# A change to a kernel

A Trainium2 kernel in raw Bass for eight cores. Each change is traced through the code before it is run; then its result is given, and at the end why.

## The inputs

From the reference program:

~~~python
kernel_name = 'mk_recurrent_d1_jaxref_2048_3717c6'
~~~

The reference program's inputs, by name, type and shape, before any split over the cores:

~~~text
L0_attn_x: float32 [4, 4096, 2048]
L0_attn_nu_log: float32 [256]
L0_attn_theta_log: float32 [256]
L0_attn_B_re: float32 [256, 2048]
L0_attn_B_im: float32 [256, 2048]
L0_attn_C_re: float32 [2048, 256]
L0_attn_C_im: float32 [2048, 256]
L0_attn_D: float32 [2048]
L0_ffn_w_router: float32 [2048]
L0_ffn_b_router: float32 []
L0_ffn_norm1_w: float32 [2048]
L0_ffn_wv: float32 [2048, 2048]
L0_ffn_bv: float32 [2048]
L0_ffn_wo: float32 [2048, 2048]
L0_ffn_norm2_w: float32 [2048]
L0_ffn_w_gate: float32 [2048, 5632]
L0_ffn_w_up: float32 [2048, 5632]
L0_ffn_w_down: float32 [5632, 2048]
~~~

## The kernel

This version passes the check below. Parts that the changes do not touch are left out, as marked.

~~~python
import numpy as np
import contextlib
import concourse.bass as bass
import concourse.mybir as mybir
from concourse.bass_utils import run_bass_kernel_spmd
F32 = mybir.dt.float32
BF16 = mybir.dt.bfloat16
U8 = mybir.dt.uint8
AL = mybir.AluOpType
AF = mybir.ActivationFunctionType
D = 2048
NK = 16
T = 2048
TS = 1024
NSUB = 2
FFC = 44
NG = 2
NR = 5
NWT = 32 + 2 * FFC + 3 * NK
L = 512
NCH = T // L
INV_D = float(np.float32(1.0 / D))
TWOPI = float(np.float32(2 * np.pi))
PI = float(np.pi)
C_NU, C_TH, C_MAG, C_COS, C_SIN = 0, 2, 4, 6, 8
C_S1, C_S2 = 10, 12
C_SW = 14
C_GR, C_GIM = 16, 18
C_BS = 20
C_T1, C_GAM = 24, 26
C_WR, C_WI = 28, 30
STARTS = [5, 8, 10, 12, 14, 16, 19, 21]
def stream_tile(w):
    if w < 64:
        return w % 32
    return 32 + (w - 64) % (NWT - 32)
def w_p3(s, e):
    return 32 * s + e
def w_p4(s, d):
    return 32 * s + NK + d
def w_p5(s, j):
    return 64 + (NWT - 32) * s + 2 * j
def w_p6(s, d):
    return 64 + (NWT - 32) * s + 2 * FFC + 3 * d
def unit_bank(u):
    return [0, 1, 2, 3, 6, 4, 5][u % 7] if u < 32 else (u - 32) % 6
def unit_ahead(u):
    return max(w for w in range(u) if unit_bank(w) == unit_bank(u))
DVE_CAST = [2, 5, 8, 11, 14]
NCA = NK - len(DVE_CAST)
def act_casts(k):
    return k + 1 - dve_casts(k)
def dve_casts(k):
    return len([t for t in DVE_CAST if t <= k])
def gu_pair(s, n):
    return n % 3 if s == 0 else (n + 2) % 4
def dn_bank(d):
    return 4 if d % 2 == 0 else 0
def xh_no(s, d):
    if s == 0:
        return d if d < 8 else None
    return None if 4 <= d < 10 else 8 + d if d < 4 else 2 + d
def hsq_no(s, d):
    return NK + NK * s + d
def st_tiles(e):
    return [] if e < 3 or e > 12 else [e - 3] if e < 7 else [2 * e - 10, 2 * e - 9]
NB_TILES = [0, 3, 3, 3, 4, 1, 2, 5, 3, 3, 5]
def nb_tiles(j):
    return range(sum(NB_TILES[:j]), sum(NB_TILES[:j + 1]))
R_START = 24
def u_units(c):
    return 2 * c
def build_nc():
    nc = bass.Bass("TRN2", target_bir_lowering=False)
    xT = nc.dram_tensor("xT", [D, T], F32, kind="ExternalInput")
    xNB = nc.dram_tensor("xNB", [D, T], F32, kind="ExternalInput")
    xTok = nc.dram_tensor("xTok", [TS, D], F32, kind="ExternalInput")
    xNBTok = nc.dram_tensor("xNBTok", [T, D], F32, kind="ExternalInput")
    wst = nc.dram_tensor("wst", [NWT, 128, 2048], F32, kind="ExternalInput")
    Bcat = nc.dram_tensor("Bcat", [128, NK * 512], F32, kind="ExternalInput")
    vparams = nc.dram_tensor("vparams", [128, 64], F32, kind="ExternalInput")
    router_w = nc.dram_tensor("router_w", [128, 16], F32, kind="ExternalInput")
    lru_in = nc.dram_tensor("lru_in", [128, 4], F32, kind="ExternalInput")
    brouter = nc.dram_tensor("brouter", [128, 1], F32, kind="ExternalInput")
    cmask = nc.dram_tensor("cmask", [128, 1], F32, kind="ExternalInput")
    out_d = nc.dram_tensor("out", [D, T], F32, kind="ExternalOutput")
    hsp = nc.dram_tensor("hspill", [D, T], F32)
    rowsp = nc.dram_tensor("rowspill", [3, TS], F32)
    nbrow = nc.dram_tensor("nbrow", [2 * NCH, L], F32)
    m_bc = nc.alloc_sbuf_tensor("m_bc", [128, T], F32)
    r_bc = nc.alloc_sbuf_tensor("r_bc", [128, T], F32)
    rr1_bc = nc.alloc_sbuf_tensor("rr1_bc", [128, T], F32)
    mask_bc = nc.alloc_sbuf_tensor("mask_bc", [128, T], U8)
    Hbf = nc.alloc_sbuf_tensor("Hbf", [128, 4 * T], BF16)
    vp = nc.alloc_sbuf_tensor("vp", [128, 64], F32)
    small = nc.alloc_sbuf_tensor("small", [128, 32], F32)
    ones_f = nc.alloc_sbuf_tensor("ones_f", [128, 128], F32)
    ones_bf = nc.alloc_sbuf_tensor("ones_bf", [128, 128], BF16)
    negones_bf = nc.alloc_sbuf_tensor("negones_bf", [128, 1], BF16)
    cmask_sb = nc.alloc_sbuf_tensor("cmask_sb", [128, 1], F32)
    br_sb = nc.alloc_sbuf_tensor("br_sb", [128, 1], F32)
    sw_sb = nc.alloc_sbuf_tensor("sw_sb", [128, 16], F32)
    tm = nc.alloc_sbuf_tensor("tm", [128, 80], F32)
    sw_t = nc.alloc_sbuf_tensor("sw_t", [128, 16], F32)
    arena = nc.alloc_sbuf_tensor("arena", [128, 164 * 256], F32)
    arena_bf = arena.ap().bitcast(BF16)
    def arF(off_kb, cols):
        return arena[:, off_kb * 256:off_kb * 256 + cols]
    def arB(off_kb, cols):
        return arena_bf[:, off_kb * 512:off_kb * 512 + cols]
    ps = [nc.alloc_psum_tensor("ps%d" % i, [128, 512], F32) for i in range(8)]
    x0 = [arF(4 * k, TS) for k in range(NK)]
    v_pl = [Hbf[:, e * TS:(e + 1) * TS] if e < 8 else arB(2 * e, TS) for e in range(NK)]
    h2_pl = [arB(32 + 2 * k, TS) for k in range(NK)]
    h1_pl = [arB(64 + 2 * k, TS) for k in range(NK)]
    ff_pl = [arB(2 * j if j < 16 else 96 + 2 * (j - 16) if j < 28 else 64 + 2 * (j - 28), TS)
             for j in range(FFC)]
    xl = [arF(o, TS) for o in (96, 100, 0, 4, 8, 12)]
    hr0 = [arF(104, TS), arF(108, TS)]
    accS = arF(104, TS)
    rowQ = arF(112, TS)
    xh = [arF(120 + 4 * i, TS) for i in range(4)]
    hsq = [arB(136, TS), arB(138, TS)]
    gx = [arF(136, 512), arF(138, 512)]
    t5 = [arF(140, 512), arF(142, 512)]
    ring = [arB(144 + 4 * i, 2048) for i in range(NR)]
    w1n = arB(109, 2 * NK)
    cpair, negc = tm[:, 16:18], tm[:, 0:NK]
    rms2 = [rr1_bc[:, s * TS:(s + 1) * TS] for s in range(NSUB)]
    hr1 = rr1_bc[:, 0:TS]
    tab = arF(112, 4 * L)
    Rre = [tab[:, 2 * g * L:(2 * g + 1) * L] for g in range(NG)]
    Rim = [tab[:, (2 * g + 1) * L:(2 * g + 2) * L] for g in range(NG)]
    tA, tB = arF(136, 256), arF(137, 256)
    bcat = arB(64, NK * 512)
    up_all = arF(80, 4 * L)
    upl = [up_all[:, i * L:(i + 1) * L] for i in range(4)]
    cpl = [arF(88 + 2 * i, L) for i in range(4)]
    pT = [rr1_bc[:, 0:L], rr1_bc[:, L:2 * L]]
    xc = [arB(120, NK * L), arB(96, NK * L)]
    nbt = [arF(24, 1024), arF(28, 1024)]
    nbst = arF(22, 12 * 32)
    nbtm = [tm[:, 8 * c:8 * c + 8] for c in range(NCH)]
    st1, mv1 = arF(104, 12 * NK), arF(108, 16)
    nbm, nbr = arF(136, L), arF(138, L)
    xc_buf = [0, 1, 0, 1, 0, 0, 0, 0]
    xc_use = [1, 1, 2, 2, 3, 4, 5, 6]
    es = contextlib.ExitStack()
    def sem(name):
        return es.enter_context(nc.semaphore(name))
    vp_in = sem("vp_in")
    small_in = sem("small_in")
    x0_in = [sem("x0_in%d" % i) for i in range(NK)]
    xl_in = [sem("xl_in%d" % i) for i in range(6)]
    rt_in = [sem("rt_in0"), sem("rt_in1")]
    xh_in = [sem("xh_in%d" % i) for i in range(4)]
    hr_in = [sem("hr_in0"), sem("hr_in1"), sem("hr_in2")]
    x6_in = [sem("x6_in0"), sem("x6_in1")]
    h6_in = [sem("h6_in0"), sem("h6_in1")]
# ... lines 160 to 189 left out
    rt_acc = sem("rt_acc")
    r_mm = sem("r_mm")
    mask_rdy = sem("mask_rdy")
    xl_sub = sem("xl_sub")
    h1_rdy = sem("h1_rdy")
    h1_dve = sem("h1_dve")
    p_mm = sem("p_mm")
    p_ev = sem("p_ev")
    v_rdy = sem("v_rdy")
    hsq_rdy = sem("hsq_rdy")
    hsq_mm = sem("hsq_mm")
    rms_dve = sem("rms_dve")
    rms_rdy = sem("rms_rdy")
    h2_tt = sem("h2_tt")
    h2_rdy = sem("h2_rdy")
    bs_mm = sem("bs_mm")
    bs_ev = sem("bs_ev")
    nbt_in = [sem("nbt_in0"), sem("nbt_in1")]
    nb_acc = sem("nb_acc")
    nrow_out = sem("nrow_out")
    nb_in = sem("nb_in")
    nb_free = sem("nb_free")
    u_mm = sem("u_mm")
    u_ev = sem("u_ev")
    nb_var = sem("nb_var")
    nb_root = sem("nb_root")
    h_made = sem("h_made")
    g_mm = sem("g_mm")
    up_mm = sem("up_mm")
    silu_rdy = sem("silu_rdy")
    ff_rdy = sem("ff_rdy")
    dn_mm = sem("dn_mm")
    ps_free = sem("ps_free")
    sel_rdy = sem("sel_rdy")
    g_rdy = sem("g_rdy")
    ep_done = sem("ep_done")
    def smc(c, w=1):
        return small[:, c:c + w]
    def o_tile(s, d):
        if xh_no(s, d) is None:
            return x0[d] if s == 0 else xl[(2 * NK + d - 4) % 6]
        return xh[xh_no(s, d) % 4]
    def spill_sem(s, d):
        if xh_no(s, d) is None:
            return (spilled_x0, 128) if s == 0 else (spilled_xl[d - 4], 16)
        return spilled[xh_no(s, d) % 4], 16 * (xh_no(s, d) // 4 + 1)
    def tensor(E):
        def weights(w):
            E.wait_ge(w_in[w % NR], 16 * (w // NR + 1))
            return ring[w % NR]
        def square_sum(n, bank, first, last):
            E.wait_ge(hsq_rdy, n + 1)
            for q in range(2):
                mm = E.matmul(ps[bank + q][:, :], ones_bf[:, :], hsq[n % 2][:, q * 512:(q + 1) * 512],
                              start=first, stop=last)
            mm.then_inc(hsq_mm, 1)
        def x_sum():
            E.wait_ge(acc_rdy, 1)
            for q in range(2):
                E.matmul(ps[6 + q][:, :], ones_f[:, :], accS[:, q * 512:(q + 1) * 512],
                         start=True, stop=True).then_inc(sm_mm, 1)
        def u_pair(c, pr):
            buf = xc[xc_buf[c]]
            E.wait_ge(u_ev, u_units(c) + pr)
            for i in range(2):
                for k in range(NK):
                    if i == 0 and k % 4 == 0:
                        E.wait_ge(xc_in[xc_buf[c]][k // 4], 16 * xc_use[c])
                    p = k * 512 + (pr + 2 * i) * 128
                    mm = E.matmul(ps[6 + i][:, :], bcat[:, p:p + 128], buf[:, k * L:(k + 1) * L],
                                  start=k == 0, stop=k == NK - 1)
            mm.then_inc(u_mm, 1)
        def b_sums():
            E.wait_ge(b_in, 16)
            for pl in range(4):
                for k in range(NK):
                    p = k * 512 + pl * 128
                    mm = E.matmul(ps[6][:, pl:pl + 1], bcat[:, p:p + 128], negones_bf[:, :],
                                  start=k == 0, stop=k == NK - 1)
            mm.then_inc(bs_mm, 1)
        def c_sum(e, wt):
            for k in range(NK):
                mm = E.matmul(ps[7][:, 2 * e:2 * e + 2], wt[:, k * 128:(k + 1) * 128], w1n[:, 2 * k:2 * k + 2],
                              start=k == 0, stop=k == NK - 1)
            mm.then_inc(c_mm, 1)
# ... lines 275 to 279 left out
        for k in range(NK):
# ... lines 281 to 284 left out
            for u in range(4):
                mm = E.matmul(ps[unit_bank(u)][:, :], first[u // 2][:, k * 128:(k + 1) * 128],
                              h1_pl[k][:, u % 2 * 512:(u % 2 + 1) * 512], start=k == 0, stop=k == NK - 1)
                if k == NK - 1:
                    mm.then_inc(p_mm, 1)
            square_sum(k, 4, k == 0, k == NK - 1)
        E.wait_ge(c_rd, 2)
        x_sum()
        for s in range(NSUB):
            for e in range(2 if s == 0 else 0, NK):
# ... lines 295 to 297 left out
                for q in range(2):
# ... lines 299 to 303 left out
                    for k in range(NK):
                        if s == 1 and e == 0 and q == 0:
                            E.wait_ge(h1_rdy, NCA + k + 1)
                        mm = E.matmul(ps[unit_bank(u)][:, :], wt[:, k * 128:(k + 1) * 128],
                                      h1_pl[k][:, q * 512:(q + 1) * 512], start=k == 0, stop=k == NK - 1)
                    mm.then_inc(p_mm, 1)
                    if s == 0 and q == 0:
                        if e >= 4:
# ... lines 312 to 315 left out
            for d in range(NK):
                wt = weights(w_p4(s, d))
                for q in range(2):
                    u = 64 * s + 32 + 2 * d + q
                    E.wait_ge(p_ev, unit_ahead(u) + 1)
                    for e in range(NK):
                        if d == 0:
                            E.wait_ge(v_rdy, 32 * s + 2 * e + q + 1)
                        mm = E.matmul(ps[unit_bank(u)][:, :], wt[:, e * 128:(e + 1) * 128],
                                      v_pl[e][:, q * 512:(q + 1) * 512], start=e == 0, stop=e == NK - 1)
                    mm.then_inc(p_mm, 1)
                if d >= 2:
                    if d == 2 and s == 0:
# ... lines 329 to 332 left out
        for s in range(NSUB):
            for j in range(FFC):
                wg = weights(w_p5(s, j))
                if j == 0:
                    E.wait_ge(h2_rdy, NK * (s + 1))
# ... lines 338 to 357 left out
                if s == 0 and j == 2:
                    E.wait_ge(rms_dve, 2)
                    b_sums()
                if s == 0 and j == STARTS[0]:
                    E.wait_ge(bs_ev, 1)
                if s == 0 and j - 1 in STARTS:
                    u_pair(STARTS.index(j - 1), 1)
                if s == 0 and j == R_START:
                    E.wait_ge(u_ev, u_units(2 * NCH))
                    E.wait_ge(w_sum, 1)
                    E.matmul(ps[6][:, 0:1], ones_f[:, :], sw_t[:, 0:1], start=True, stop=True).then_inc(s2_mm, 1)
                if s == 0 and j - R_START - NK in (0, 1):
# ... lines 370 to 375 left out
                    mm.then_inc(r_mm, 1)
                wu = weights(w_p5(s, j) + 1)
                for q in range(2):
                    bank = 2 * gu_pair(s, 2 * j + q) + 1
# ... lines 380 to 382 left out
                    mm.then_inc(up_mm, 1)
                if s == 0 and j in STARTS:
                    u_pair(STARTS.index(j), 0)
            for d in range(NK):
                b0 = dn_bank(d)
                for q in range(2):
# ... lines 389 to 394 left out
                    if s == 0 and d == 0:
                        E.wait_ge(u_ev, u_units(2 * NCH))
                    for t in range(3):
                        wd = weights(w_p6(s, d) + t)
# ... lines 399 to 413 left out
    def vector(E):
# ... lines 415 to 438 left out
        def mean_of_first():
            for q in range(2):
                cc = q * 512
                E.wait_ge(sm_mm, q + 1)
                mm = E.tensor_single_scalar(m_bc[:, cc:cc + 512], ps[6 + q][:, :], INV_D, AL.mult)
            mm.then_inc(m_rdy, 1)
            E.drain()
# ... lines 446 to 458 left out
        def scale_of_first():
            for q in range(2):
                cs = slice(q * 512, (q + 1) * 512)
                E.tensor_single_scalar(r_bc[:, cs], r_bc[:, cs], 1e-5, AL.add)
            E.drain()
            for q in range(2):
                cs = slice(q * 512, (q + 1) * 512)
                E.reciprocal(r_bc[:, cs], r_bc[:, cs]).then_inc(r_dve, 1)
        def c_read(e):
            E.wait_ge(c_mm, 2 if e < 2 else max(e + 1, 4))
            E.tensor_copy(cpair, ps[7][:, 2 * e:2 * e + 2]).then_inc(c_rd, 1)
            E.drain()
            E.tensor_tensor(negc[:, e:e + 1], cpair[:, 0:1], cpair[:, 1:2], AL.add)
            E.drain()
        var, t0, rv = tm[:, 24:32], tm[:, 32:40], tm[:, 48:56]
        rc, rc2 = tm[:, 56:64], tm[:, 64:72]
        def token_var():
            for i in range(8):
                E.bn_aggr(mv1[:, 2 * i:2 * i + 2], st1[:, 24 * i:24 * i + 24])
            E.drain()
            E.tensor_copy(tm[:, 72:80], mv1[:, 0:16:2])
            E.tensor_copy(var, mv1[:, 1:16:2])
            E.drain()
# ... lines 482 to 492 left out
        def router_acc(t):
            k, acc = t % NK, xh[2 + t // NK]
            E.wait_ge(rt_in[t % 2], 16 * (t // 2 + 1))
            if k == 0:
                E.tensor_single_scalar(acc, xh[t % 2], sw_sb[:, 0:1], AL.mult).then_inc(rt_acc, 1)
            else:
                E.scalar_tensor_tensor(acc, xh[t % 2], sw_sb[:, k:k + 1], acc, AL.mult, AL.add).then_inc(rt_acc, 1)
            E.drain()
        def router_mask(s):
            E.wait_ge(r_mm, s + 1)
            for q in range(2):
                cs = slice(s * TS + q * 512, s * TS + (q + 1) * 512)
                E.scalar_tensor_tensor(pT[q], m_bc[:, cs], smc(C_SW), ps[6 + q][:, :], AL.mult, AL.subtract)
            E.drain()
            for q in range(2):
                cs = slice(s * TS + q * 512, s * TS + (q + 1) * 512)
                E.tensor_tensor(pT[q], pT[q], r_bc[:, cs], AL.mult)
            E.drain()
            for q in range(2):
                cs = slice(s * TS + q * 512, s * TS + (q + 1) * 512)
                mm = E.tensor_single_scalar(mask_bc[:, cs], pT[q], br_sb[:, 0:1], AL.is_lt)
            mm.then_inc(mask_rdy, 1)
        def h1_sub(k):
            n = NK + k
            E.wait_ge(xl_in[n % 6], 16 * (n // 6 + 1))
            E.tensor_tensor(xl[n % 6], xl[n % 6], m_bc[:, TS:2 * TS], AL.subtract).then_inc(xl_sub, 1)
        def rms_of(s):
            E.wait_ge(hsq_mm, hsq_no(s, NK))
            for q in range(2):
                E.tensor_scalar(rms2[s][:, q * 512:(q + 1) * 512], ps[6 + q][:, :], INV_D, 1e-6, AL.mult, AL.add)
            E.drain()
            E.reciprocal(rms2[s][:, 0:512], rms2[s][:, 0:512])
            E.reciprocal(rms2[s][:, 512:1024], rms2[s][:, 512:1024])
            E.drain().then_inc(rms_dve, 1)
        def h2_scale(s, i):
            if s == 1:
                E.wait_ge(hr_in[2], 16 * (i + 1))
                E.tensor_tensor(hr1, hr1, rms2[1], AL.mult).then_inc(h2_tt, 1)
                return
            buf = hr0[i % 2]
            src = x0[NK - 1 - i] if i < 8 else buf
            if i >= 8:
                E.wait_ge(hr_in[i % 2], 16 * ((i - 8) // 2 + 1))
            elif i >= 2:
                E.wait_ge(h2_rdy, i - 1)
            E.tensor_tensor(buf, src, rms2[0], AL.mult).then_inc(h2_tt, 1)
        def table_level(t):
            g, n = t % 2, 2 << (t // 2)
# ... lines 541 to 571 left out
        re_one, im_one = slice(1, 4 * L, 2 * L), slice(L + 1, 4 * L, 2 * L)
        def chunk_turn():
            a, b, c, d = tab[:, re_end], tab[:, im_end], tab[:, re_one], tab[:, im_one]
            E.tensor_tensor(smc(C_WR, 2), a, c, AL.mult)
            E.tensor_tensor(smc(C_S1, 2), b, d, AL.mult)
            E.tensor_tensor(smc(C_WI, 2), a, d, AL.mult)
            E.tensor_tensor(smc(C_S2, 2), b, c, AL.mult)
            E.drain()
            E.tensor_tensor(smc(C_WR, 2), smc(C_WR, 2), smc(C_S1, 2), AL.subtract)
            E.tensor_tensor(smc(C_WI, 2), smc(C_WI, 2), smc(C_S2, 2), AL.add)
            E.drain()
            E.tensor_single_scalar(smc(C_WI, 2), smc(C_WI, 2), -1.0, AL.mult)
            E.drain()
        def token_sums(out, tile):
            E.bn_stats(out[:, 0:6], tile[:, 0:512])
            return E.bn_stats(out[:, 6:12], tile[:, 512:1024])
        def nb_var_of(c):
            E.drain()
            for i in range(4):
                E.bn_aggr(tm[:, 32 + 2 * i:34 + 2 * i], nbst[:, 96 * c + 24 * i:96 * c + 24 * i + 24])
            E.drain()
            E.tensor_copy(nbtm[c][:, 0:4], tm[:, 32:40:2])
            E.tensor_single_scalar(nbtm[c][:, 4:8], tm[:, 33:40:2], 1e-5, AL.add)
            E.drain()
            E.reciprocal(nbtm[c][:, 4:8], nbtm[c][:, 4:8])
            E.drain().then_inc(nb_var, 1)
        def u_out(c, g):
            E.wait_ge(u_mm, u_units(c) + g + 1)
            if c < NCH and g == 0:
                E.wait_ge(nb_in, 32 * (c + 1))
            cc = (c % NCH) * L
            mb, rb = (nbm, nbr) if c < NCH else (m_bc[:, cc:cc + L], r_bc[:, cc:cc + L])
            E.scalar_tensor_tensor(upl[2 * g], mb, smc(C_BS + 2 * g), ps[6][:, :], AL.mult, AL.add)
            E.scalar_tensor_tensor(upl[2 * g + 1], mb, smc(C_BS + 2 * g + 1), ps[7][:, :],
                                   AL.mult, AL.add).then_inc(u_ev, 1)
            E.drain()
            E.tensor_tensor(upl[2 * g], upl[2 * g], rb, AL.mult)
            mm = E.tensor_tensor(upl[2 * g + 1], upl[2 * g + 1], rb, AL.mult)
            if c < NCH and g == 1:
                mm.then_inc(nb_free, 1)
            E.drain()
        def turn(g):
            ur, ui, cr, ci = upl[2 * g], upl[2 * g + 1], cpl[2 * g], cpl[2 * g + 1]
            E.tensor_tensor(pT[0], ur, Rre[g], AL.mult)
            E.tensor_tensor(cr, ui, Rim[g], AL.mult)
            E.tensor_tensor(pT[1], ur, Rim[g], AL.mult)
            E.tensor_tensor(ci, ui, Rre[g], AL.mult)
            E.drain()
            E.tensor_tensor(cr, pT[0], cr, AL.subtract)
            E.tensor_tensor(ci, pT[1], ci, AL.add)
            E.drain()
        def scan(c):
# ... lines 624 to 626 left out
            E.drain()
            if c == 2 * NCH - 1:
                return
            gr, gi = up_all[:, re_end], up_all[:, im_end]
# ... lines 631 to 637 left out
            E.drain()
            if c == NCH - 1:
                E.tensor_single_scalar(smc(C_GR, 2), smc(C_GR, 2), cmask_sb[:, 0:1], AL.mult)
                E.tensor_single_scalar(smc(C_GIM, 2), smc(C_GIM, 2), cmask_sb[:, 0:1], AL.mult)
                E.drain()
        def turn_back(c, g):
            gr, gi = upl[2 * g], upl[2 * g + 1]
            cc = (c % NCH) * L
            hr = Hbf[:, 2 * g * T + cc:2 * g * T + cc + L]
            hi = Hbf[:, (2 * g + 1) * T + cc:(2 * g + 1) * T + cc + L]
# ... lines 648 to 676 left out
        for s in range(NSUB):
            c0 = s * TS
            for e in range(NK):
# ... lines 680 to 683 left out
                for q in range(2):
                    n = 32 * s + 2 * e + q
                    u = 64 * s + 2 * e + q
                    cc = c0 + q * 512
                    E.wait_ge(p_mm, u + 1)
                    if n >= 2:
                        E.wait_ge(v_rdy, n - 1)
# ... lines 691 to 700 left out
                if s == 0:
                    for t in st_tiles(e):
                        E.wait_ge(xl_in[t % 6], 16 * (t // 6 + 1))
                        token_sums(st1[:, 12 * t:12 * t + 12], xl[t % 6]).then_inc(st_acc, 1)
                    if e in (4, 6, 8, 10):
                        decay_part(e // 2 - 2)
# ... lines 707 to 719 left out
            for d in range(NK):
# ... lines 721 to 731 left out
                    E.wait_ge(xl_in[m % 6], 16 * (m // 6 + 1))
                E.tensor_tensor(xt, xt, m_bc[:, c0:c0 + TS], AL.subtract)
                E.drain()
                E.tensor_tensor(xt, xt, r_bc[:, c0:c0 + TS], AL.mult)
                E.drain()
                for q in range(2):
                    E.wait_ge(p_mm, u + q + 1)
                    E.tensor_tensor(xt[:, q * 512:(q + 1) * 512], xt[:, q * 512:(q + 1) * 512],
                                    ps[unit_bank(u + q)][:, :], AL.add).then_inc(p_ev, 1)
                if s == 0 and d >= 1:
                    h1_sub(d - 1)
                    if d == NK - 1:
                        h1_sub(d)
                if s == 1 and d < 4:
                    h2_scale(0, 12 + d)
                if s == 1 and d == 4:
                    chunk_turn()
        for s in range(NSUB):
            c0 = s * TS
            for j in range(FFC):
                if s == 0 and j == 0:
                    for d in range(4, 10):
                        E.wait_ge(*spill_sem(1, d))
                for q in range(2):
                    n = 2 * FFC * s + 2 * j + q
                    E.wait_ge(silu_rdy, n + 1)
                    E.wait_ge(up_mm, n + 1)
                    E.tensor_tensor(ff_pl[j][:, q * 512:(q + 1) * 512], t5[q],
                                    ps[2 * gu_pair(s, 2 * j + q) + 1][:, :], AL.mult).then_inc(ff_rdy, 1)
                    if s == 0 and q == 0 and j - 1 in STARTS:
                        turn(1)
                    if s == 0 and q == 0 and j - 2 in STARTS[NCH:]:
                        turn_back(STARTS.index(j - 2), 0)
                if s == 0 and j == 0:
                    rms_of(1)
                if s == 0 and j == 2:
# ... lines 768 to 770 left out
                    E.drain().then_inc(bs_ev, 1)
                if s == 0 and j - 1 in STARTS:
                    scan(STARTS.index(j - 1))
                if s == 0 and j - 2 in STARTS[NCH:]:
                    turn_back(STARTS.index(j - 2), 1)
                    if j - 2 == STARTS[-1]:
                        E.sem_inc(h_made, 1)
                if s == 0 and j == R_START - 1:
                    E.tensor_tensor(sw_t[:, 0:8], sw_sb[:, 0:8], sw_sb[:, 8:16], AL.add)
                    E.drain()
                    E.tensor_tensor(sw_t[:, 8:12], sw_t[:, 0:4], sw_t[:, 4:8], AL.add)
                    E.drain()
                    E.tensor_tensor(sw_t[:, 12:14], sw_t[:, 8:10], sw_t[:, 10:12], AL.add)
                    E.drain()
                    E.tensor_tensor(sw_t[:, 0:1], sw_t[:, 12:13], sw_t[:, 13:14], AL.add).then_inc(w_sum, 1)
                if s == 0 and j == R_START:
                    E.wait_ge(s2_mm, 1)
                    E.tensor_copy(smc(C_SW), ps[6][:, 0:1]).then_inc(mask_rdy, 1)
                if s == 0 and R_START <= j < R_START + NK:
                    router_acc(2 * (j - R_START))
                    router_acc(2 * (j - R_START) + 1)
                if s == 0 and j - R_START - NK in (0, 1):
                    router_mask(j - R_START - NK)
                for n in nb_tiles(j) if s == 0 else []:
                    E.wait_ge(nbt_in[n % 2], 16 * (n // 2 + 1))
                    token_sums(nbst[:, 12 * n:12 * n + 12], nbt[n % 2]).then_inc(nb_acc, 1)
                    if n % 8 == 7:
                        nb_var_of(n // 8)
                if s == 0 and j in STARTS:
                    u_out(STARTS.index(j), 0)
                    turn(0)
                    u_out(STARTS.index(j), 1)
            for d in range(NK):
                b0 = dn_bank(d)
                n = NK * s + d
                x6, h6 = xh[d % 2], xh[2 + d % 2]
                if s == 0 and d >= 1 and d <= 8:
                    if d == 1:
                        E.wait_ge(rms_rdy, 2)
                    h2_scale(1, 2 * (d - 1))
                E.wait_ge(x6_in[d % 2], 16 * (n // 2 + 1))
                E.wait_ge(h6_in[d % 2], 16 * (n // 2 + 1))
                for q in range(2):
                    cs = slice(q * 512, (q + 1) * 512)
                    cc = c0 + q * 512
# ... lines 816 to 836 left out
    def scalar(E):
        def decay_part(step):
            if step == 0:
                E.activation(smc(C_S1, 2), smc(C_NU, 2), AF.Abs)
                E.drain()
                E.activation(smc(C_S1, 2), smc(C_S1, 2), AF.Exp, bias=0.0, scale=-1.0)
                E.drain()
                E.activation(smc(C_S1, 2), smc(C_S1, 2), AF.Ln, bias=1.0, scale=1.0)
                E.copy(smc(C_S2, 2), smc(C_NU, 2))
                E.drain().then_inc(act_set, 1)
            elif step == 1:
                E.wait_ge(dve_set, 1)
                E.activation(smc(C_MAG, 2), smc(C_MAG, 2), AF.Exp, bias=0.0, scale=1.0)
                E.drain()
                E.activation(smc(C_MAG, 2), smc(C_MAG, 2), AF.Exp, bias=0.0, scale=-1.0).then_inc(act_set, 1)
                E.activation(smc(C_TH, 2), smc(C_TH, 2), AF.Exp, bias=0.0, scale=1.0)
                E.drain()
            elif step == 2:
                E.wait_ge(dve_set, 2)
                E.activation(smc(C_GAM, 2), smc(C_GAM, 2), AF.Sqrt, bias=0.0, scale=1.0).then_inc(act_set, 1)
                E.copy(smc(C_S1, 2), smc(C_TH, 2)).then_inc(act_set, 1)
            else:
                E.wait_ge(dve_set, 3)
                E.activation(smc(C_SIN, 2), smc(C_S1, 2), AF.Sin, bias=0.0, scale=1.0)
                E.activation(smc(C_S2, 2), smc(C_S1, 2), AF.Sin, bias=0.0, scale=0.5)
                E.drain().then_inc(act_set, 1)
        def square(n, src):
            if n >= 2:
                E.wait_ge(hsq_mm, n - 1)
            E.activation(hsq[n % 2], src, AF.Square, bias=0.0, scale=1.0).then_inc(hsq_rdy, 1)
        def rows_out(row, bank):
            E.copy(row[0:1, 0:512], ps[bank][0:1, :])
            E.copy(row[0:1, 512:1024], ps[bank + 1][0:1, :]).then_inc(row_cp, 1)
        def token_root():
            E.wait_ge(tm_var, 1)
            E.activation(tm[:, 56:72], tm[:, 56:72], AF.Sqrt, bias=0.0, scale=1.0).then_inc(tm_root, 1)
        def h1_scale(s, k):
            if s == 1:
                E.wait_ge(xl_sub, k + 1)
                E.wait_ge(p_mm, 32)
            E.activation(h1_pl[k], x0[k] if s == 0 else xl[(NK + k) % 6], AF.Identity, bias=0.0,
                         scale=vp[:, 16 + k:16 + k + 1]).then_inc(h1_rdy, 1)
        def nb_to_rows(c):
            E.wait_ge(nb_root, c + 1)
            for i in range(2):
                E.dma_start(out=nbrow[2 * c + i].rearrange("(p j) -> p j", j=4),
                            in_=nbtm[c][:, 4 * i:4 * i + 4]).then_inc(nrow_out, 16)
        def nb_to_all(c):
            E.wait_ge(nrow_out, 32 * (c + 1))
            if c == 0:
                E.wait_ge(hsq_mm, hsq_no(1, NK))
            else:
                E.wait_ge(nb_free, c)
            for i, to in enumerate((nbm, nbr)):
                E.dma_start(out=to, in_=nbrow[2 * c + i:2 * c + i + 1, :].broadcast_to([128, L])).then_inc(nb_in, 16)
        def hr_load(s, i):
            if s == 0:
                k = NK - 1 - i
                E.wait_ge(*spill_sem(0, k))
                E.wait_ge(h2_rdy, i - 1)
                E.dma_start(out=hr0[i % 2], in_=hsp[k * 128:(k + 1) * 128, 0:TS]).then_inc(hr_in[i % 2], 16)
            else:
                E.wait_ge(*spill_sem(1, i))
                E.wait_ge(h2_rdy, NK + i)
                E.dma_start(out=hr1, in_=hsp[i * 128:(i + 1) * 128, TS:2 * TS]).then_inc(hr_in[2], 16)
        def h2_cast(s, i):
            n = NK * s + i
            k = NK - 1 - i if s == 0 else i
            if s == 0 and i == 0:
                E.wait_ge(spilled_x0, 128)
            E.wait_ge(h2_tt, n + 1)
            E.activation(h2_pl[k], hr0[i % 2] if s == 0 else hr1, AF.Identity, bias=0.0,
                         scale=vp[:, 32 + k:32 + k + 1]).then_inc(h2_rdy, 1)
        E.wait_ge(vp_in, 16)
        for k in range(NK):
# ... lines 912 to 915 left out
        for q in range(2):
            cs = slice(q * 512, (q + 1) * 512)
            E.wait_ge(rr_dve, q + 1)
            E.activation(rr1_bc[:, cs], rr1_bc[:, cs], AF.Sqrt, bias=0.0, scale=1.0).then_inc(rr_rdy, 1)
        for s in range(NSUB):
            for e in range(NK):
                for q in range(2):
                    u = 64 * s + 2 * e + q
                    E.wait_ge(p_ev, u + 1)
                    E.activation(v_pl[e][:, q * 512:(q + 1) * 512], t5[q], AF.Identity,
                                 bias=vp[:, 48 + e:48 + e + 1], scale=1.0).then_inc(v_rdy, 1)
                if s == 0:
                    if e == 4:
# ... lines 929 to 933 left out
                    if e == 14:
                        for q in range(2):
                            cs = slice(q * 512, (q + 1) * 512)
                            E.wait_ge(r_dve, q + 1)
                            E.activation(r_bc[:, cs], r_bc[:, cs], AF.Sqrt, bias=0.0, scale=1.0).then_inc(r_rdy, 1)
                if s == 1 and e == 2:
                    E.wait_ge(rms_dve, 1)
                    E.activation(rms2[0], rms2[0], AF.Sqrt, bias=0.0, scale=1.0).then_inc(rms_rdy, 1)
                if s == 1 and e >= 4:
                    h2_cast(0, e - 4)
                    if e >= 10:
                        hr_load(0, e - 2)
            for d in range(NK):
                E.wait_ge(p_ev, 64 * s + 32 + 2 * d + 2)
                square(hsq_no(s, d), o_tile(s, d))
                if s == 0 and d >= 1:
                    h1_scale(1, d - 1)
                    if d == NK - 1:
                        h1_scale(1, d)
                if s == 1 and d < 4:
                    h2_cast(0, 12 + d)
                    if d < 2:
                        hr_load(0, 14 + d)
        for s in range(NSUB):
            for j in range(FFC):
                for q in range(2):
                    n = 2 * FFC * s + 2 * j + q
                    E.wait_ge(g_mm, n + 1)
                    if j >= 1:
                        E.wait_ge(ff_rdy, n - 1)
                    elif s == 1:
                        E.wait_ge(ep_done, 31 + q)
                    E.activation(t5[q], ps[2 * gu_pair(s, 2 * j + q)][:, :], AF.Silu, bias=0.0,
                                 scale=1.0).then_inc(silu_rdy, 1)
                if s == 0 and j == 0:
                    E.wait_ge(rms_dve, 2)
                    E.activation(rms2[1], rms2[1], AF.Sqrt, bias=0.0, scale=1.0).then_inc(rms_rdy, 1)
                if s == 0 and j in STARTS[:NCH]:
                    nb_to_all(STARTS.index(j))
                for n in nb_tiles(j) if s == 0 else []:
                    if n % 8 == 7:
                        rt = nbtm[n // 8][:, 4:8]
                        E.wait_ge(nb_var, n // 8 + 1)
                        E.activation(rt, rt, AF.Sqrt, bias=0.0, scale=1.0).then_inc(nb_root, 1)
                        nb_to_rows(n // 8)
            if s == 0:
                hr_load(1, 0)
            for d in range(NK):
                if s == 0 and d >= 1 and d <= 8:
                    h2_cast(1, 2 * (d - 1))
                    hr_load(1, 2 * (d - 1) + 1)
                for q in range(2):
                    E.wait_ge(sel_rdy, 32 * s + 2 * d + q + 1)
                    E.activation(gx[q], gx[q], AF.Silu, bias=0.0, scale=1.0).then_inc(g_rdy, 1)
                if s == 0 and d >= 1 and d <= 8:
                    h2_cast(1, 2 * (d - 1) + 1)
                    if d < 8:
                        hr_load(1, 2 * d)
    def sync(E):
        def rows_of(t, k, s):
            return t[k * 128:(k + 1) * 128, s * TS:(s + 1) * TS]
# ... lines 995 to 999 left out
            elif n >= 2:
                E.wait_ge(h1_rdy, act_casts(NK - 1))
                E.wait_ge(h1_dve, dve_casts(NK - 1))
                E.wait_ge(hsq_rdy, NK)
                E.wait_ge(acc_rdy, 1)
            if n < NK:
                src = xTok.ap().rearrange("(p j) d -> p j d", j=8)[:, n // 2, n % 2 * 1024:(n % 2 + 1) * 1024]
            else:
                src = rows_of(xT, n % NK if n < 2 * NK else n - 2 * NK + 4, 1)
            E.dma_start(out=xl[n % 6], in_=src).then_inc(xl_in[n % 6], 16)
        def xh_load(s, d):
            n = xh_no(s, d)
            if n >= 4:
                prev = [(t, k) for t in range(2) for k in range(NK) if xh_no(t, k) == n - 4][0]
                E.wait_ge(spilled[n % 4], 16 * (n // 4))
                E.wait_ge(hsq_rdy, hsq_no(*prev) + 1)
            E.dma_start(out=xh[n % 4], in_=rows_of(xT, d, s)).then_inc(xh_in[n % 4], 16)
        def to_rows():
            E.wait_ge(tm_root, 1)
            for i in range(3):
                E.dma_start(out=rowsp[i].rearrange("(p j) -> p j", j=8),
                            in_=tm[:, 56 + 8 * i:64 + 8 * i]).then_inc(row_out, 16)
            E.wait_ge(row_out, 48)
            E.dma_start(out=m_bc[:, TS:2 * TS], in_=rowsp[2:3, :].broadcast_to([128, TS])).then_inc(bc_in, 16)
            E.wait_ge(bc_in, 16)
            E.dma_start(out=rr1_bc[:, TS:2 * TS], in_=rowsp[1:2, :].broadcast_to([128, TS])).then_inc(bc_in, 16)
            E.dma_start(out=r_bc[:, TS:2 * TS], in_=rowsp[0:1, :].broadcast_to([128, TS])).then_inc(bc_in, 16)
        E.dma_start(out=vp[:, :], in_=vparams.ap()).then_inc(vp_in, 16)
        for k in range(NK):
            E.dma_start(out=x0[k], in_=rows_of(xT, k, 0)).then_inc(x0_in[k], 16)
        E.wait_ge(w_in[3], 16)
        for n in range(2):
            xl_load(n)
        E.dma_start(out=small[:, 0:4], in_=lru_in.ap()).then_inc(small_in, 16)
        E.dma_start(out=sw_sb[:, :], in_=router_w.ap()).then_inc(small_in, 16)
        E.dma_start(out=br_sb[:, :], in_=brouter.ap()).then_inc(small_in, 16)
        E.dma_start(out=cmask_sb[:, :], in_=cmask.ap()).then_inc(small_in, 16)
        E.wait_ge(w_in[4], 16)
        for n in range(2, NK + 6):
            xl_load(n)
            if 12 <= n < 15:
                xh_load(0, n - 12)
        to_rows()
        for s in range(NSUB):
            for d in range(NK):
                if s == 0 and d < 5:
                    xh_load(0, d + 3)
                elif s == 0 and d < 8:
                    xh_load(1, d - 5)
                elif s == 1 and d == 0:
                    xh_load(1, 3)
                elif s == 1 and (2 <= d < 6 or 11 <= d < 13):
                    xh_load(1, d + 8 if d < 6 else d + 3)
                if s == 1 or d < 8:
                    E.wait_ge(p_ev, 64 * s + 32 + 2 * d + 2)
                    E.dma_start(out=rows_of(hsp, d, s), in_=o_tile(s, d)).then_inc(spill_sem(s, d)[0], 16)
                if s == 0 and 1 <= d < NK - 5:
                    xl_load(NK + d + 5)
            if s == 0:
                E.wait_ge(p_ev, 64)
                for d in range(NK - 1, 7, -1):
                    E.dma_start(out=rows_of(hsp, d, s), in_=x0[d]).then_inc(spilled_x0, 16)
                for n in range(2 * NK, 2 * NK + 6):
                    xl_load(n)
        def x6_load(s, d):
            if NK * s + d >= 2:
                E.wait_ge(ep_done, 2 * (NK * s + d - 2) + 2)
            E.dma_start(out=xh[d % 2], in_=rows_of(xT, d, s)).then_inc(x6_in[d % 2], 16)
        def h6_load(s, d):
            n = NK * s + d
            if n >= 2:
                E.wait_ge(stored[d % 2], 16 * (n // 2))
            E.dma_start(out=xh[2 + d % 2], in_=rows_of(hsp, d, s)).then_inc(h6_in[d % 2], 16)
        E.wait_ge(p_mm, 128)
        for n in range(8 * NCH):
            if n >= 2:
                E.wait_ge(nb_acc, n - 1)
            E.dma_start(out=nbt[n % 2], in_=xNBTok[n // 8 * L:(n // 8 + 1) * L, :].rearrange(
                "(p j) d -> p j d", j=4)[:, n % 8 // 2, n % 2 * 1024:(n % 2 + 1) * 1024]).then_inc(nbt_in[n % 2], 16)
        E.wait_ge(u_mm, u_units(2 * NCH))
        for d in range(NK):
            E.wait_ge(*spill_sem(0, d))
            E.wait_ge(*spill_sem(1, d))
        for t in range(2 * NK):
            if t >= 2:
                E.wait_ge(rt_acc, t - 1)
            E.dma_start(out=xh[t % 2], in_=rows_of(xT, t % NK, t // NK)).then_inc(rt_in[t % 2], 16)
        E.wait_ge(rt_acc, 2 * NK)
        E.wait_ge(r_mm, 2)
        for n in range(2):
            x6_load(0, n)
            h6_load(0, n)
        for n in range(2 * NK):
            s, d = n // NK, n % NK
            E.wait_ge(ep_done, 2 * n + 2)
            E.dma_start(out=rows_of(out_d, d, s), in_=xh[2 + d % 2]).then_inc(stored[d % 2], 16)
# ... lines 1096 to 1100 left out
    def gpsimd(E):
        def b_load():
            E.wait_ge(p_mm, 96)
            E.dma_start(out=bcat, in_=Bcat.ap()).then_inc(b_in, 16)
        def chunk_load(c):
            buf = xc[xc_buf[c]].rearrange("p (k t) -> p k t", k=NK)
            src = (xNB if c < NCH else xT).ap().rearrange("(k p) t -> p k t", p=128)
            if c == 0:
                for d in range(12, 16):
                    E.wait_ge(*spill_sem(1, d))
                E.wait_ge(hsq_rdy, hsq_no(1, NK))
            elif c == 1:
                E.wait_ge(h2_rdy, NK)
                E.wait_ge(hsq_rdy, hsq_no(1, NK))
                for d in range(4, 10):
                    E.wait_ge(*spill_sem(1, d))
            elif c < 5:
                E.wait_ge(u_mm, u_units(c - 1))
            else:
                E.wait_ge(u_mm, u_units(c))
            cc = (c % NCH) * L
            for i in range(4):
                E.dma_start(out=buf[:, 4 * i:4 * i + 4, :],
                            in_=src[:, 4 * i:4 * i + 4, cc:cc + L]).then_inc(xc_in[xc_buf[c]][i], 16)
        for w in range(64 + 2 * (NWT - 32)):
            if 2 <= w < NR:
                E.wait_ge(x0_in[[7, 11, 14][w - 2]], 16)
            if w >= NR:
                used = w - NR
                i = (used - 64) % (NWT - 32)
                s = (used - 64) // (NWT - 32)
                if used < 64:
                    E.wait_ge(p_mm, 2 * used + 2)
                elif i < 2 * FFC:
                    E.wait_ge(up_mm if i % 2 else g_mm, 2 * (FFC * s + i // 2) + 2)
                else:
                    d, t = (i - 2 * FFC) // 3, (i - 2 * FFC) % 3
                    E.wait_ge(dn_mm, 6 * (NK * s + d) + 3 + t + 1)
                if used == w_p4(1, 14):
                    b_load()
                if used == w_p5(0, 1):
                    chunk_load(0)
                if used == w_p5(0, 4):
                    chunk_load(1)
                for c in range(2, 2 * NCH):
                    if used == w_p5(0, STARTS[c - 2 if c < 5 else c - 1] + 1) + 1:
                        chunk_load(c)
            E.dma_start(out=ring[w % NR], in_=wst[stream_tile(w)]).then_inc(w_in[w % NR], 16)
    with nc.Block() as block:
        block.tensor(tensor)
        block.vector(vector)
        block.scalar(scalar)
        block.sync(sync)
        block.gpsimd(gpsimd)
    es.close()
    return nc
_CACHE = {}
def _pack_inputs(inputs):
    f32 = np.float32
    x = np.asarray(inputs["L0_attn_x"], f32)
# ... lines 1161 to 1181 left out
    def col16(v):
        return np.ascontiguousarray(np.asarray(v, f32).reshape(NK, 128).T)
# ... lines 1184 to 1196 left out
    for c in range(8):
# ... lines 1198 to 1202 left out
        m.update(xT=xs, xNB=xnb, cmask=cm,
                 xTok=np.ascontiguousarray(x[b, half * T + TS:(half + 1) * T, :]),
                 xNBTok=np.ascontiguousarray(x[b, 0:T, :]))
        in_maps.append(m)
    return in_maps
def kernel(**inputs):
    in_maps = _pack_inputs(inputs)
    if "nc" not in _CACHE:
        _CACHE["nc"] = build_nc()
    nc = _CACHE["nc"]
    res = run_bass_kernel_spmd(nc, in_maps, core_ids=list(range(8)))
    out = np.empty((4, 4096, D), np.float32)
    for c in range(8):
        b, half = c // 2, c % 2
        out[b, half * T:(half + 1) * T, :] = res.results[c]["out"].T
    return out
~~~

## The check

Each version is built for the chip and then run in the instruction-level simulator with its race detector on. The run must end, and the outputs must be finite and agree with the reference within bounds. A version can fail by a data race, a semaphore race, a deadlock, NaN or inf, wrong values, a read of memory that it has not written, or a refusal by the build. The simulator fills memory that was never written with NaN and refuses most reads of bytes that still belong to an earlier tile.

## Change 1, to the kernel above

~~~diff
--- before.py
+++ after.py
@@ -29,7 +29,7 @@
 C_BS = 20
 C_T1, C_GAM = 24, 26
 C_WR, C_WI = 28, 30
-STARTS = [5, 8, 10, 12, 14, 16, 19, 21]
+STARTS = [4, 7, 10, 12, 14, 16, 19, 21]
 def stream_tile(w):
     if w < 64:
         return w % 32
@@ -64,9 +64,11 @@
     return NK + NK * s + d
 def st_tiles(e):
     return [] if e < 3 or e > 12 else [e - 3] if e < 7 else [2 * e - 10, 2 * e - 9]
-NB_TILES = [0, 3, 3, 3, 4, 1, 2, 5, 3, 3, 5]
+NBO = 10
+def nbo_tiles(d):
+    return [d - 2] if 2 <= d < 2 + NBO else []
 def nb_tiles(j):
-    return range(sum(NB_TILES[:j]), sum(NB_TILES[:j + 1]))
+    return [NBO + 2 * j, NBO + 2 * j + 1] if j <= 10 else []
 R_START = 24
 def u_units(c):
     return 2 * c
@@ -138,8 +140,8 @@
     cpl = [arF(88 + 2 * i, L) for i in range(4)]
     pT = [rr1_bc[:, 0:L], rr1_bc[:, L:2 * L]]
     xc = [arB(120, NK * L), arB(96, NK * L)]
-    nbt = [arF(24, 1024), arF(28, 1024)]
-    nbst = arF(22, 12 * 32)
+    nbt = [arF(80 + 4 * i, 1024) for i in range(4)] + [arF(24, 1024), arF(28, 1024)]
+    nbst = tm[:, 40:64]
     nbtm = [tm[:, 8 * c:8 * c + 8] for c in range(NCH)]
     st1, mv1 = arF(104, 12 * NK), arF(108, 16)
     nbm, nbr = arF(136, L), arF(138, L)
@@ -204,7 +206,7 @@
     h2_rdy = sem("h2_rdy")
     bs_mm = sem("bs_mm")
     bs_ev = sem("bs_ev")
-    nbt_in = [sem("nbt_in0"), sem("nbt_in1")]
+    nbt_in = [sem("nbt_in%d" % i) for i in range(6)]
     nb_acc = sem("nb_acc")
     nrow_out = sem("nrow_out")
     nb_in = sem("nb_in")
@@ -223,6 +225,8 @@
     sel_rdy = sem("sel_rdy")
     g_rdy = sem("g_rdy")
     ep_done = sem("ep_done")
+    def nbt_no(n):
+        return (n % 4, n // 4 + 1) if n < NBO else (4 + n % 2, (n - NBO) // 2 + 1)
     def smc(c, w=1):
         return small[:, c:c + w]
     def o_tile(s, d):
@@ -586,15 +590,22 @@
             E.bn_stats(out[:, 0:6], tile[:, 0:512])
             return E.bn_stats(out[:, 6:12], tile[:, 512:1024])
         def nb_var_of(c):
-            E.drain()
-            for i in range(4):
-                E.bn_aggr(tm[:, 32 + 2 * i:34 + 2 * i], nbst[:, 96 * c + 24 * i:96 * c + 24 * i + 24])
-            E.drain()
             E.tensor_copy(nbtm[c][:, 0:4], tm[:, 32:40:2])
             E.tensor_single_scalar(nbtm[c][:, 4:8], tm[:, 33:40:2], 1e-5, AL.add)
             E.drain()
             E.reciprocal(nbtm[c][:, 4:8], nbtm[c][:, 4:8])
             E.drain().then_inc(nb_var, 1)
+        def nb_sums(n):
+            buf, use = nbt_no(n)
+            E.wait_ge(nbt_in[buf], 16 * use)
+            token_sums(nbst[:, 12 * (n % 2):12 * (n % 2) + 12], nbt[buf]).then_inc(nb_acc, 1)
+            if n % 2 == 1:
+                i = n % 8 // 2
+                E.drain()
+                E.bn_aggr(tm[:, 32 + 2 * i:34 + 2 * i], nbst)
+                E.drain()
+            if n % 8 == 7:
+                nb_var_of(n // 8)
         def u_out(c, g):
             E.wait_ge(u_mm, u_units(c) + g + 1)
             if c < NCH and g == 0:
@@ -746,6 +757,8 @@
                     h2_scale(0, 12 + d)
                 if s == 1 and d == 4:
                     chunk_turn()
+                for n in nbo_tiles(d) if s == 1 else []:
+                    nb_sums(n)
         for s in range(NSUB):
             c0 = s * TS
             for j in range(FFC):
@@ -792,10 +805,7 @@
                 if s == 0 and j - R_START - NK in (0, 1):
                     router_mask(j - R_START - NK)
                 for n in nb_tiles(j) if s == 0 else []:
-                    E.wait_ge(nbt_in[n % 2], 16 * (n // 2 + 1))
-                    token_sums(nbst[:, 12 * n:12 * n + 12], nbt[n % 2]).then_inc(nb_acc, 1)
-                    if n % 8 == 7:
-                        nb_var_of(n // 8)
+                    nb_sums(n)
                 if s == 0 and j in STARTS:
                     u_out(STARTS.index(j), 0)
                     turn(0)
@@ -877,6 +887,9 @@
             E.activation(h1_pl[k], x0[k] if s == 0 else xl[(NK + k) % 6], AF.Identity, bias=0.0,
                          scale=vp[:, 16 + k:16 + k + 1]).then_inc(h1_rdy, 1)
         def nb_to_rows(c):
+            rt = nbtm[c][:, 4:8]
+            E.wait_ge(nb_var, c + 1)
+            E.activation(rt, rt, AF.Sqrt, bias=0.0, scale=1.0).then_inc(nb_root, 1)
             E.wait_ge(nb_root, c + 1)
             for i in range(2):
                 E.dma_start(out=nbrow[2 * c + i].rearrange("(p j) -> p j", j=4),
@@ -954,6 +967,9 @@
                     h2_cast(0, 12 + d)
                     if d < 2:
                         hr_load(0, 14 + d)
+                for n in nbo_tiles(d) if s == 1 else []:
+                    if n % 8 == 7:
+                        nb_to_rows(n // 8)
         for s in range(NSUB):
             for j in range(FFC):
                 for q in range(2):
@@ -972,9 +988,6 @@
                     nb_to_all(STARTS.index(j))
                 for n in nb_tiles(j) if s == 0 else []:
                     if n % 8 == 7:
-                        rt = nbtm[n // 8][:, 4:8]
-                        E.wait_ge(nb_var, n // 8 + 1)
-                        E.activation(rt, rt, AF.Sqrt, bias=0.0, scale=1.0).then_inc(nb_root, 1)
                         nb_to_rows(n // 8)
             if s == 0:
                 hr_load(1, 0)
@@ -1014,6 +1027,12 @@
                 E.wait_ge(spilled[n % 4], 16 * (n // 4))
                 E.wait_ge(hsq_rdy, hsq_no(*prev) + 1)
             E.dma_start(out=xh[n % 4], in_=rows_of(xT, d, s)).then_inc(xh_in[n % 4], 16)
+        def nb_load(n):
+            buf, use = nbt_no(n)
+            if use > 1:
+                E.wait_ge(nb_acc, n - 3 if n < NBO else n - 1)
+            E.dma_start(out=nbt[buf], in_=xNBTok[n // 8 * L:(n // 8 + 1) * L, :].rearrange(
+                "(p j) d -> p j d", j=4)[:, n % 8 // 2, n % 2 * 1024:(n % 2 + 1) * 1024]).then_inc(nbt_in[buf], 16)
         def to_rows():
             E.wait_ge(tm_root, 1)
             for i in range(3):
@@ -1050,6 +1069,10 @@
                     xh_load(1, 3)
                 elif s == 1 and (2 <= d < 6 or 11 <= d < 13):
                     xh_load(1, d + 8 if d < 6 else d + 3)
+                if s == 1 and d == 0:
+                    E.wait_ge(p_mm, 96)
+                if s == 1 and d < NBO:
+                    nb_load(d)
                 if s == 1 or d < 8:
                     E.wait_ge(p_ev, 64 * s + 32 + 2 * d + 2)
                     E.dma_start(out=rows_of(hsp, d, s), in_=o_tile(s, d)).then_inc(spill_sem(s, d)[0], 16)
@@ -1071,11 +1094,8 @@
                 E.wait_ge(stored[d % 2], 16 * (n // 2))
             E.dma_start(out=xh[2 + d % 2], in_=rows_of(hsp, d, s)).then_inc(h6_in[d % 2], 16)
         E.wait_ge(p_mm, 128)
-        for n in range(8 * NCH):
-            if n >= 2:
-                E.wait_ge(nb_acc, n - 1)
-            E.dma_start(out=nbt[n % 2], in_=xNBTok[n // 8 * L:(n // 8 + 1) * L, :].rearrange(
-                "(p j) d -> p j d", j=4)[:, n % 8 // 2, n % 2 * 1024:(n % 2 + 1) * 1024]).then_inc(nbt_in[n % 2], 16)
+        for n in range(NBO, 8 * NCH):
+            nb_load(n)
         E.wait_ge(u_mm, u_units(2 * NCH))
         for d in range(NK):
             E.wait_ge(*spill_sem(0, d))
@@ -1138,9 +1158,9 @@
                     E.wait_ge(dn_mm, 6 * (NK * s + d) + 3 + t + 1)
                 if used == w_p4(1, 14):
                     b_load()
-                if used == w_p5(0, 1):
+                if used == w_p5(0, 0):
                     chunk_load(0)
-                if used == w_p5(0, 4):
+                if used == w_p5(0, 3):
                     chunk_load(1)
                 for c in range(2, 2 * NCH):
                     if used == w_p5(0, STARTS[c - 2 if c < 5 else c - 1] + 1) + 1:
~~~

### Trace

1. The hunks, in diff order.
   - `STARTS` begins 4, 7 instead of 5, 8.
   - `NB_TILES` goes. Tiles 0..9 run in P4 of s=1 (`nbo_tiles(d) = [d-2]`), and tiles 10..31 run two per j for j = 0..10.
   - `nbt` becomes six buffers: 80, 84, 88, 92 KB, then 24 and 28 KB. `nbst` moves to `tm[:, 40:64]`.
   - `nbt_in` has six semaphores, and `nbt_no` gives buffer and use.
   - `nb_var_of` loses its aggregation. `nb_sums` aggregates each odd tile into `tm[:, 32:40]`.
   - The vector loops call `nb_sums`.
   - `nb_to_rows` takes over the Sqrt and is also called in P4 of scalar.
   - `nb_load` on sync runs at d = 0..9 behind `p_mm` 96, and the rest run after `p_mm` 128.
   - `chunk_load(0)` and `chunk_load(1)` move to used = 64 and 70.

2. Do the new buffers at 80..96 KB hold live data? `h1_pl[8..15]` lies there. The last P3 matmul of s=1 makes `p_mm` 32+32+32 = 96, and sync has `E.wait_ge(p_mm, 96)` before `nb_load(0)`. `bcat` is 8192 bf16, so 64..80 KB, and it is disjoint. `upl` and `cpl` (80..96) are written from `u_out(0,0)` at j=4 onward, on the vector engine. That follows `nb_sums(9)` at d=11 on the same engine, with drains between. The region is clear.

3. Are buffers reused too early? n=4 (buffer 0, use 2) waits `nb_acc` 1, and n=9 (buffer 1, use 3) waits 6, so tile 5 has been read. n=10 and n=11 are first uses of 24 and 28 KB, issued after `p_mm` 128, when the `v_pl[12..15]` reads are over. n=12 waits 11 and n=31 waits 30. `ff_pl[12]` reaches 24 KB only at j=12, after tile 31 at j=10. Each buffer has one load in flight.

4. Does `tm` clash? `nbtm` takes 0:32, the aggregates 32:40 and `nbst` 40:64. The row DMA reading `tm[:, 56:80]` ended at `row_out` 48, which sync waited for before any `nb_load`; the vector engine then waits on `nbt_in`. `negc` (0:16) is made in `c_read`, on the vector engine in P3, and `nbtm[0]` is written only at d=9 of P4. The hidden evacuation lines are not guessed at.

5. Are the vector hazards inside `nb_sums` closed? An odd tile drains, `bn_aggr(..., nbst)` reads 24 columns, and another drain follows. So `nb_var_of` reads finished aggregates and the next tile's `bn_stats` cannot overtake the read. The removed leading drain is replaced by this one.

6. Can the new waits form a cycle? Sync at d waits `nb_acc` d-3, given by the vector engine at d-2. The vector engine at d needs the load issued on sync at d-2. Scalar at d=9 waits `nb_var` 1, from the vector engine at d=9, whose matmuls need squares only from d=6 or earlier. The `p_mm` 96 wait needs nothing from a later sync line. No cycle appears.

7. The chunk loads. At used = 64 weights through 68 are issued, up to the gate of j=2. `chunk_load(0)` waits for spills 12..15 and `hsq_rdy` 48, which cover the four `xh` slots it overwrites. The last square needs the d=13 sum, made in P4 on the printed pattern. `chunk_load(1)` at used = 70 keeps `h2_rdy` 16 and its spill waits. Chunks 2, 3 and 4 follow j = 5, 8, 11 with `u_mm` 2, 4, 6. These hold.

8. Now the row semaphores, on the scalar queue. `nb_to_rows(c)` issues two DMAs, each `.then_inc(nrow_out, 16)`, and `nb_to_all(c)` does `E.wait_ge(nrow_out, 32 * (c + 1))`. Does a wait still see only its own chunk's increments? In the old order, `NB_TILES` put n=7, 15, 23, 31 at j = 3, 6, 8, 10, and `nb_to_all` 0, 1, 2, 3 ran at j = 5, 8, 10, 12. Within one j, `nb_to_all` comes first. So the order was rows0, all0, rows1, all1, rows2, all2, rows3, all3: never more than 32 outstanding.

9. The new order: n=7 at d=9 of P4. n=15 is 10+2j+1, so j=2. n=23 is at j=6 and n=31 at j=10. `nb_to_all` runs at j = 4, 7, 10, 12. The scalar sequence is rows0, rows1 (j=2), all0 (j=4), rows2 (j=6), all1 (j=7), all2 then rows3 (j=10), all3.

10. At j=4 the wait is `nrow_out` >= 32 while four DMAs, 64 in total, have been issued. Is rows0 known to be complete before rows1 is issued? Between them scalar waits on `p_ev`, `hsq_mm`, `g_mm`, `ff_rdy`, `rms_dve`, `nb_var` and `nb_root`; none follows from `nrow_out`. The vector engine reaches `nb_sums(15)` without it. The only wait on `nrow_out` is in `nb_to_all`. Being on one queue does not help: the Trainium skill's DMA page states that completion is not FIFO per issuing engine, and that two in-flight DMAs sharing a semaphore can fill each other's count.

11. So the wait for 32 can be met by a mixture of chunk 0 and chunk 1 increments. The same holds at j=7: 64 is awaited with 96 possible. The broadcast read of `nbrow[0:2]` then has no proven order with its writes; that is the consequence, reached after the ambiguous wait itself.

12. Remaining places: `nb_in` still has one chunk in flight, since c >= 1 waits `nb_free` c, given by `u_out(c-1,1)` at j = 4, 7, 10. `bs_ev` is given at j=2, ahead of the wait at j=4.

13. Weighing: buffers, drains and ordering in the new tile pipeline hold. The one fault is the shared count of `nrow_out`, fixed by program order on every schedule. The numbers would probably come out right in time, because rows0 is issued far ahead, but a detector that checks which increments may meet a wait is expected to report `nb_to_all(0)`. The forecast is a semaphore race, with a data race on `nbrow` as the less likely label.

Verdict before the run: it fails with a semaphore race (chance of passing: 10 in 100).

### Result

The version failed with a semaphore race.

~~~text
SemaphoreRace: Activation (I-16600) waits for semaphore $211 nrow_out >= 32, which can be met by Activation (I-16545) (incremented it to 16), Activation (I-16546) (incremented it to 32) and also by Activation (I-16586) (incremented it to 48), Activation (I-16587) (incremented it to 64): on hardware the wait may pass after either.
~~~

## Trying a fix

Steps 9 to 11 found it. I-16600 is `nb_to_all(0)` waiting for 32; I-16545 and I-16546 are the DMAs of `nb_to_rows(0)`, I-16586 and I-16587 those of `nb_to_rows(1)`, now issued first. The patch alternates two semaphores, which also cures `nb_to_all(1)` and needs no extra wait.

~~~diff
--- before.py
+++ after.py
@@ -209,5 +209,5 @@
     nbt_in = [sem("nbt_in%d" % i) for i in range(6)]
     nb_acc = sem("nb_acc")
-    nrow_out = sem("nrow_out")
+    nrow_out = [sem("nrow_out0"), sem("nrow_out1")]
     nb_in = sem("nb_in")
     nb_free = sem("nb_free")
@@ -894,7 +894,7 @@
             for i in range(2):
                 E.dma_start(out=nbrow[2 * c + i].rearrange("(p j) -> p j", j=4),
-                            in_=nbtm[c][:, 4 * i:4 * i + 4]).then_inc(nrow_out, 16)
+                            in_=nbtm[c][:, 4 * i:4 * i + 4]).then_inc(nrow_out[c % 2], 16)
         def nb_to_all(c):
-            E.wait_ge(nrow_out, 32 * (c + 1))
+            E.wait_ge(nrow_out[c % 2], 32 * (c // 2 + 1))
             if c == 0:
                 E.wait_ge(hsq_mm, hsq_no(1, NK))
~~~

On each semaphore the next chunk's DMAs follow the previous wait: `nb_to_rows(2)` at j=6 follows `nb_to_all(0)` at j=4, and `nb_to_rows(3)` at j=10 follows `nb_to_all(1)` at j=7. The waits are 32, 32, 64, 64. One more semaphore is used. The main risk is a second fault in the moved tile pipeline or the left-out lines; its printed reuse, drains and waits recount cleanly, so passing is likely. Chance of passing: 85 in 100.

The patched version passed the check.

The run confirms that two alternating semaphores end the reported race in the simulator; the patched version was not run on a chip. The patch cures the fault: each count is awaited before the next pair on it is issued, and no wait or order is added. It costs one more semaphore and keeps the whole change, with `nb_to_rows(1)` still issued before `nb_to_all(0)`. No other printed place needs mending.

## Why change 1 failed

The deciding rule is in the Trainium skill's DMA page: two DMAs in flight on one semaphore can fill each other's count. Before the change, scalar's program order protected these lines, since each `nb_to_all(c)` wait came before the next chunk's pair was issued. A chip could broadcast `nbrow` rows that have not landed; it was not run.

The trace in hindsight. The forecast was right, and steps 8 to 10 decided it: they hold, and step 11 draws the conclusion that the run reported.

Step 4 left the hidden evacuation lines open, and step 7 took the d=13 sum from "the printed pattern", a guess. The pass of the patched version supports both in the simulator.

To carry over. When work that feeds a shared cumulative DMA semaphore is moved earlier, list the issues and waits in the new program order and check, for every wait, that each later group is ordered after that wait or after the completion of the increments that the wait counts.
